# A change to a kernel

A Trainium2 kernel in raw Bass. Each change is traced through the code before it is run; then its result is given, and at the end why.

## The inputs

From the reference program:

~~~python
kernel_name = 'mk_seq_preln_d1_jaxref_r8_418462'
_drawn_inputs = setup_inputs
def setup_inputs(seed: int=0):
    np.random.seed(seed)
    _w = jnp.asarray
    def _L0_attn_setup():
        import jax, jax.numpy as jnp
        import numpy as np
        key = jax.random.key(seed)
        k1, k2, k3 = jax.random.split(key, 3)
        B, S, D, N = (2, 256, 128, 16)
        H = D // N
        x = jax.random.normal(k1, (B, S, D), dtype=jnp.float32)
        W_qkv = jax.random.normal(k2, (N, D, 3 * H), dtype=jnp.float32) / np.sqrt(D).astype(np.float32)
        W_out = jax.random.normal(k3, (N, H, D), dtype=jnp.float32) / np.sqrt(D).astype(np.float32)
        return {'x': x, 'W_qkv': W_qkv, 'W_out': W_out}
    _L0_attn_in = _L0_attn_setup()
    def _L0_ffn_setup():
        import jax, jax.numpy as jnp
        import numpy as np
        E, K = (8, 2)
        B, S, H, F = (2, 256, 128, 512)
        EPS = 1e-12
        def _expert_ffn(xf, Wi_e, bi_e, Wg_e, bg_e, Wo_e, bo_e, g_e, b_e):
            h = jax.nn.gelu(xf @ Wi_e + bi_e, approximate=False) * jax.nn.sigmoid(xf @ Wg_e + bg_e)
            r = xf + (h @ Wo_e + bo_e)
            mu = jnp.mean(r, axis=-1, keepdims=True)
            var = jnp.mean(jnp.square(r - mu), axis=-1, keepdims=True)
            return (r - mu) * jax.lax.rsqrt(var + EPS) * g_e + b_e
        key = jax.random.key(seed)
        ks = jax.random.split(key, 8)
        s = 0.02
        return {'x': jax.random.normal(ks[0], (B, S, H), jnp.float32), 'Wr': jax.random.normal(ks[1], (H, E), jnp.float32) * s, 'br': jnp.zeros((E,), jnp.float32), 'Wi': jax.random.normal(ks[2], (E, H, F), jnp.float32) * s, 'bi': jnp.zeros((E, F), jnp.float32), 'Wg': jax.random.normal(ks[3], (E, H, F), jnp.float32) * s, 'bg': jnp.zeros((E, F), jnp.float32), 'Wo': jax.random.normal(ks[4], (E, F, H), jnp.float32) * s, 'bo': jnp.zeros((E, H), jnp.float32), 'gamma': jnp.ones((E, H), jnp.float32), 'beta': jnp.zeros((E, H), jnp.float32)}
    _L0_ffn_in = _L0_ffn_setup()
    _d = {'L0_attn_x': _L0_attn_in['x'], 'L0_attn_W_qkv': _L0_attn_in['W_qkv'], 'L0_attn_W_out': _L0_attn_in['W_out'], 'L0_ffn_Wr': _L0_ffn_in['Wr'], 'L0_ffn_br': _L0_ffn_in['br'], 'L0_ffn_Wi': _L0_ffn_in['Wi'], 'L0_ffn_bi': _L0_ffn_in['bi'], 'L0_ffn_Wg': _L0_ffn_in['Wg'], 'L0_ffn_bg': _L0_ffn_in['bg'], 'L0_ffn_Wo': _L0_ffn_in['Wo'], 'L0_ffn_bo': _L0_ffn_in['bo'], 'L0_ffn_gamma': _L0_ffn_in['gamma'], 'L0_ffn_beta': _L0_ffn_in['beta']}
    _x0 = _d['L0_attn_x']
    _d['L0_attn_x'] = jax.random.normal(jax.random.fold_in(jax.random.key(seed), 1), (16, 512, 128), dtype=_x0.dtype)
    del _x0
    return _d
def setup_inputs(seed=0):
    import zlib
    import numpy as np
    out = dict(_drawn_inputs(seed))
    spreads = {'L0_ffn_br': (0.0, 0.1),
     'L0_ffn_bi': (0.0, 0.8),
     'L0_ffn_bg': (0.0, 0.8),
     'L0_ffn_bo': (0.0, 0.34),
     'L0_ffn_gamma': (1.0, 0.2),
     'L0_ffn_beta': (0.0, 0.1)}
    factors = {'L0_ffn_Wi': 5.908, 'L0_ffn_Wg': 8.0, 'L0_ffn_Wo': 5.387}
    for name, (base, spread) in spreads.items():
        noise = np.random.default_rng([zlib.crc32(name.encode()), seed]).standard_normal(out[name].shape)
        drawn = base * np.exp(spread * noise) if base else spread * noise
        out[name] = jnp.asarray(drawn.astype(out[name].dtype))
    for name, factor in factors.items():
        out[name] = (out[name] * factor).astype(out[name].dtype)
    return out
~~~

## The kernel

This version passes the check below. Parts that the changes do not touch are left out, as marked.

~~~python
import concourse.bass as bass
from concourse import mybir
from contextlib import ExitStack
def attention_and_routed_experts(nc, x, w_qkv, w_out, wr, br, wi, bi, wg, bg, wo, bo, gamma, beta, out,
                                 BATCHES=16):
    F32, F32R, BF16, I32 = mybir.dt.float32, mybir.dt.float32r, mybir.dt.bfloat16, mybir.dt.int32
    ALU, ACT, AX = mybir.AluOpType, mybir.ActivationFunctionType, mybir.AxisListType
    B, S, D = x.shape
    NH, _, HD3 = w_qkv.shape
    HD = HD3 // 3
    E, _, F = wi.shape
    P = 128
    NT = S // P
    G = 4
    NG = NH // G
    GROUPS_ALL = BATCHES * NG
    R = 32
    TERMS = 3
    C = TERMS + 1
    MROW = TERMS
    SCALE = float(HD) ** -0.5
    LN_EPS, EXPERT_EPS = 1e-5, 1e-12
    MASK = -1e10
    ctx = ExitStack()
    with ctx:
        part = ctx
        def sb(name, shape, dt=F32):
            return part.enter_context(nc.sbuf_tensor(name, shape, dt))
        def pb(name, shape, dt=F32):
            return part.enter_context(nc.psum_tensor(name, shape, dt))
        def sem(name):
            return ctx.enter_context(nc.semaphore(name))
        xn2_d = nc.dram_tensor("xn2_scratch", (BATCHES * S, D), F32).ap()
        q_d = nc.dram_tensor("q_scratch", (NH * HD, C, S), F32).ap()
        k_d = nc.dram_tensor("k_scratch", (NH * HD, C, S), F32).ap()
        max_d = nc.dram_tensor("max_scratch", (2, P, R), F32).ap()
        att_d = nc.dram_tensor("att_scratch", (2, 2, NH, S // HD, 4 * HD), F32).ap()
        ident = sb("ident", [P, P])
        ones_mat = sb("ones_mat", [P, P])
        identb = sb("identb", [P, P], BF16)
        maskneg = sb("maskneg", [P, P], BF16)
        wq = sb("wq", [P, P])
        wk = sb("wk", [P, P])
        wv = sb("wv", [P, P])
        wout = sb("wout", [P, D])
        wsum = sb("wsum", [P, NG, 2, HD])
        minus_half = sb("minus_half", [P, 2 * NT])
        wr_sb = sb("wr_sb", [P, E])
# ... lines 49 to 56 left out
        nmean = sb("nmean", [P, NT])
        xn = sb("xn", [P, NT, D])
        xnT = sb("xnT", [P, S])
        q_hi = sb("q_hi", [P, S], F32R)
        q_lo = sb("q_lo", [P, S], F32R)
        k_hi = sb("k_hi", [P, S], F32R)
        k_lo = sb("k_lo", [P, S], F32R)
        q_stack = sb("q_stack", [P, NG, S], F32R)
        k_pad = sb("k_pad", [P, NH, S], F32R)
        v_aug = sb("v_aug", [P, 2, NT, NH, R])
        neg_max = sb("neg_max", [P, 2, R], F32R)
        neg_maxT = sb("neg_maxT", [P, 2, R])
        PT_OFF = [0, 512, 1024, 896]
        PT_COLS = 1280
        probs = sb("probs", [P, 2, G, PT_COLS])
        o_t = sb("o_t", [P, S // R, R])
        r_den = sb("r_den", [P, 2, HD])
        r_scale = sb("r_scale", [P, 2, HD])
# ... lines 75 to 82 left out
        sa = pb("sa", [P, 2, 2, S])
# ... lines 84 to 97 left out
        zT_done, logits_done = sem("zT_done"), sem("logits_done")
        qk_stored = sem("qk_stored")
        stacked = [sem(f"stacked{g}") for g in range(NG)]
        max_stored = sem("max_stored")
        max_landed = [sem(f"max_landed{g}") for g in range(NG)]
        sa_written, sa_read = sem("sa_written"), sem("sa_read")
        maxT_done = sem("maxT_done")
        st_written, exp_done, masked = sem("st_written"), sem("exp_done"), sem("masked")
        pv_written, pv_read = sem("pv_written"), sem("pv_read")
        rden_done, rscale_done, on_done = sem("rden_done"), sem("rscale_done"), sem("on_done")
        on_stored = [sem(f"on_stored{k}") for k in range(2)]
        att_loaded, x1_done, xn2_stored = sem("att_loaded"), sem("x1_done"), sem("xn2_stored")
        NA, NB_ = 2 * NT, 3 * G
        HEAD_OF = (2, 3, 0, 1)
        SLOT = {
            0: "mT SR A0 B0 PV0 B1 A1 B2 AR XL A2 B3 PV1 B4 A3 B5 V A4 B6 PV2 B7 A5 B8 PV3 B9 out A6 B10 OT RC A7 B11 ON",
            1: "mT SR A0 B0 PV0 B1 A1 B2 A2 B3 PV1 B4 A3 B5 A4 B6 PV2 B7 ln2 A5 B8 PV3 B9 rs2 A6 B10 OT RC A7 B11 zn ON",
            2: "mT SR A0 B0 PV0 B1 A1 B2 zT A2 B3 PV1 B4 A3 B5 ln A4 B6 PV2 B7 LG A5 B8 PV3 B9 rs1 A6 B10 LGa OT RC A7 B11 xn ON",
            3: "mT SR A0 B0 PV0 B1 A1 B2 xT A2 B3 PV1 B4 A3 B5 Q A4 B6 Ql PV2 B7 A5 B8 K PV3 B9 A6 B10 Kl ST OT RC A7 B11 ON",
        }
        AHEAD = {"SR": 4, "A": 3, "mT": 2, "B": 1, "PV": 0, "OT": 0, "RC": 0, "ON": 0}
        BATCH_OF = {"ln": 2, "rs1": 2, "xn": 2, "xT": 2, "Q": 2, "Ql": 2, "K": 2, "Kl": 2, "ST": 2, "V": 1, "XL": 0,
                    "AR": -1, "out": -1, "ln2": -1, "rs2": -1, "zn": -1, "zT": -1, "LG": -1, "LGa": -1}
        FIRST = "ln rs1 xn xT Q Ql K Kl ST SR0 SR1 SR2 SR3 V"
        LAST = "AR out ln2 rs2 zn zT LG LGa"
        def schedule():
            for token in FIRST.split():
                kind = token if token in BATCH_OF else token.rstrip("0123456789")
                yield kind, 0, int(token[len(kind):] or 0)
            for s in range(-3, GROUPS_ALL):
                for token in SLOT[s % NG].split():
                    kind = token if token in BATCH_OF else token.rstrip("0123456789")
                    if kind in AHEAD:
                        n = s + AHEAD[kind]
# ... lines 132 to 139 left out
        ORDER = list(schedule())
        MISC_USERS = ("xT", "Q", "K", "V", "zT", "LG")
        MISC_ORDER = [(kind, n) for kind, _, n in ORDER if kind in MISC_USERS]
        def misc_use(kind, b):
            return MISC_ORDER.index((kind, b)) + 1
        block = attention.enter_context(nc.Block())
        @block.sync
        def _(sp):
            def load_row(b):
                sp.dma_start(x_row[:, :, :], x[b, :, :].rearrange("(i p) d -> p i d", p=P)).then_inc(x_loaded, 16)
            def stack(b):
                if b > 0:
                    for g in range(NG):
                        sp.wait_ge(stacked[g], 16 * (1 + G) * b)
                for half, (hi, lo, to, terms) in enumerate(((q_hi, q_lo, q_d, (0, 1, 0)), (k_hi, k_lo, k_d, (0, 0, 1)))):
                    sp.wait_ge(hi_done, 2 * b + half + 1)
                    sp.wait_ge(lo_done, 2 * b + half + 1)
                    for c in range(TERMS):
                        sp.dma_start(to[:, c, :], (hi, lo)[terms[c]][:, :].bitcast(F32)).then_inc(qk_stored, 16)
            def load_group(n):
                b, g = n // NG, n % NG
                sp.wait_ge(qk_stored, 16 * 2 * TERMS * (b + 1))
                if b > 0:
                    sp.wait_ge(st_written, NB_ * (n - NG + 1))
                sp.dma_start(q_stack[:, g, :].bitcast(F32), q_d.rearrange("m c s -> (m c) s")[P * g:P * g + P, :])\
                    .then_inc(stacked[g], 16)
                for j in range(G):
                    sp.dma_start(k_pad[R * j:R * j + R, G * g + j, :].bitcast(F32),
                                 k_d.rearrange("m c s -> (m c) s")[P * g + R * j:P * g + R * j + R, :])\
                        .then_inc(stacked[g], 16)
            load_row(0)
# ... lines 171 to 175 left out
            sp.dma_start(wr_sb[:, :], wr).then_inc(w_loaded, 16)
            sp.dma_start(br_bc[:, :], br.rearrange("(a e) -> a e", a=1).broadcast_to([P, E])).then_inc(w_loaded, 16)
            sp.wait_ge(consts, 2)
            for fill, to in ((q_lo, q_d), (k_lo, k_d)):
                sp.dma_start(to[:, MROW, :], fill[:, :].bitcast(F32)).then_inc(rows_filled, 16)
            sp.wait_ge(rows_filled, 32)
            for kind, _, n in ORDER:
                if kind == "ST":
                    stack(n)
                elif kind == "SR":
                    load_group(n)
                elif kind == "xT" and n + 1 < BATCHES:
                    sp.wait_ge(ln1_done, n + 1)
                    load_row(n + 1)
                elif kind == "XL":
                    sp.dma_start(x_all[:, n * NT:(n + 1) * NT, :],
                                 x[n, :, :].rearrange("(p t) d -> p t d", t=NT)).then_inc(x_all_loaded[n % 2], 16)
                elif kind == "mT":
                    g = n % NG
                    sp.wait_ge(maxT_done, n + 1)
                    if n >= 2:
                        sp.wait_ge(max_landed[(n - 2) % NG], 16 * G * ((n - 2) // NG + 1))
                    sp.dma_start(max_d[n % 2, :, :], neg_maxT[:, n % 2, :]).then_inc(max_stored, 16)
                    sp.wait_ge(max_stored, 16 * (n + 1))
                    by_u = max_d[n % 2, :, :].rearrange("(u m) r -> m u r", m=R)
                    for j in range(G):
                        sp.dma_start(q_stack[R * j + MROW:R * j + MROW + 1, g, :].bitcast(F32)
                                     .rearrange("p (i u r) -> p i u r", i=NT, r=R),
                                     by_u[NT * j:NT * j + NT, :, :].unsqueeze(0)).then_inc(max_landed[g], 16)
                elif kind == "ON":
                    b, g = n // NG, n % NG
                    sp.wait_ge(on_done, n + 1)
                    if g == 0 and b >= 2:
                        sp.wait_ge(att_loaded, 16 * 2 * (b - 1))
                    sp.dma_start(att_d[b % 2, :, G * g:G * g + G, :, :]
                                 .rearrange("mm j (r u) f -> (j r) mm (u f)", u=2),
                                 o_n[:, n % 2, :, :, :].rearrange("p mm h m -> p mm (h m)"))\
                        .then_inc(on_stored[n % 2], 16)
                elif kind == "AR":
                    for stored in on_stored:
                        sp.wait_ge(stored, 16 * 2 * (n + 1))
# ... lines 217 to 227 left out
        def _(pool):
            n_ = 0
            def c_(ins):
                nonlocal n_
                n_ += 1
                ins.then_inc(const_a, 1)
                pool.wait_ge(const_a, n_)
# ... lines 235 to 245 left out
            def inverse_deviation(b, var_done, rstd_done, rs_):
                pool.wait_ge(var_done, b + 1)
                pool.tensor_tensor(rs_[:, :], rs_[:, :], minus_half[:, 0:NT], ALU.pow).then_inc(rstd_done, 1)
            def normalise(b, dst, src, rstd_done, rs_, nm_, ready):
                pool.wait_ge(rstd_done, b + 1)
                for i in range(NT):
                    last = pool.tensor_scalar(dst[:, i, :], src(i), nm_[:, i:i + 1], rs_[:, i:i + 1],
                                              ALU.add, ALU.mult)
                last.then_inc(ready, 1)
            for kind, k, n in ORDER:
# ... lines 256 to 259 left out
                elif kind == "xn":
                    if n > 0:
                        pool.wait_ge(misc_written, misc_use("xT", n - 1))
                    pool.wait_ge(nmean1_done, n + 1)
                    normalise(n, xn, lambda i: x_row[:, i, :], rstd1_done, rstd, nmean, ln1_done)
# ... lines 265 to 289 left out
                elif kind == "zn":
                    if n > 0:
                        pool.wait_ge(xn2_stored, 16 * n)
                        pool.wait_ge(misc_written, misc_use("zT", n - 1))
                    pool.wait_ge(nmean2_done, n + 1)
                    normalise(n, xn2, lambda i: x_all[:, n * NT + i, :], rstd2_done, rstd2, nmean2, ln2_done)
        @block.tensor
        def _(pe):
            def misc_free(kind, b):
                at = misc_use(kind, b) - 1
                if at:
                    before, b_ = MISC_ORDER[at - 1]
                    done, count = {"xT": (xT_done, b_ + 1), "Q": (lo_done, 2 * b_ + 1), "K": (lo_done, 2 * b_ + 2),
                                   "V": (vaug_done, b_ + 1), "zT": (zT_done, b_ + 1),
                                   "LG": (logits_done, b_ + 1)}[before]
                    pe.wait_ge(done, count)
            def transposes(src):
                for i in range(NT):
                    last = nc.tensor.transpose(misc[:, i * P:(i + 1) * P], src(i), ident[:, :])
                last.then_inc(misc_written, 1)
            def a_step(n, s):
                i, pair, g = NT - 1 - s // 2, s % 2, n % NG
                if s == 0:
                    pe.wait_ge(stacked[g], 16 * (1 + G) * (n // NG + 1))
                if n > 0 or s >= 2:
                    pe.wait_ge(sa_read, NA * n + s - 1)
                width = max(2 * P, P * (i + 1))
                for h in range(2):
                    nc.tensor.matmul(sa[:, s % 2, h, 0:width], q_stack[:, g, i * P:(i + 1) * P],
                                     k_pad[:, G * g + 2 * pair + h, 0:width], start=True, stop=True)
                for h in range(2):
                    last = nc.tensor.matmul(sa[:, s % 2, h, i * P:(i + 1) * P], identb[:, :], maskneg[:, :],
                                            start=False, stop=True, skip_group_check=True)
                last.then_inc(sa_written, 1)
            def b_step(n, t):
                third, j, g = t // G, HEAD_OF[t % G], n % NG
                if t == 0:
                    pe.wait_ge(max_landed[g], 16 * G * (n // NG + 1))
                if n > 0 or t >= 2:
                    pe.wait_ge(exp_done, NB_ * n + t - 1)
                for kk, at, w in ([(0, 0, 512)], [(1, 0, 384)], [(3, 0, 256), (2, 256, 256)])[third]:
                    last = nc.tensor.matmul(st[:, t % 2, at:at + w], k_pad[:, G * g + j, kk * P:(kk + 1) * P],
                                            q_stack[:, g, S - w:S], start=True, stop=True)
                last.then_inc(st_written, 1)
            def pv_part(n, kk):
                b, g = n // NG, n % NG
                if kk < 3:
                    pe.wait_ge(masked, NB_ * n + G * (kk + 1))
                if kk == 0:
                    pe.wait_ge(vaug_done, b + 1)
                    pe.wait_ge(pv_read, n)
                for j in range(G):
                    w = S - kk * P
                    last = nc.tensor.matmul(pv[R * j:R * j + R, kk * P:S], v_aug[:, b % 2, kk, G * g + j, :],
                                            probs[:, n % 2, j, PT_OFF[kk]:PT_OFF[kk] + w],
                                            start=(kk == 0), stop=True, skip_group_check=True)
                if kk == NT - 1:
                    last.then_inc(pv_written, 1)
            pe.wait_ge(consts, 2)
            pe.wait_ge(w_loaded, 16 * 6)
            nc.tensor.matmul(st[:, 0, 0:D], ones_mat[:, :], wout[:, :], start=True, stop=True).then_inc(wsum_written, 1)
            pe.wait_ge(wsum_done, 1)
            for kind, k, n in ORDER:
                if kind == "A":
                    a_step(n, k)
                elif kind == "B":
                    b_step(n, k)
                elif kind == "PV":
                    pv_part(n, k)
                elif kind == "xT":
                    misc_free("xT", n)
                    pe.wait_ge(ln1_done, n + 1)
                    transposes(lambda i: xn[:, i, :])
                elif kind in ("Q", "K"):
                    misc_free(kind, n)
                    pe.wait_ge(xT_done, n + 1)
                    nc.tensor.matmul(misc[:, :], (wq if kind == "Q" else wk)[:, :], xnT[:, :],
                                     start=True, stop=True).then_inc(misc_written, 1)
                elif kind == "V":
# ... lines 369 to 384 left out
        def _(act):
            act.wait_ge(consts, 2)
            for kind, k, n in ORDER:
                if kind == "xT":
                    act.wait_ge(misc_written, misc_use("xT", n))
                    if n > 0:
                        act.wait_ge(misc_written, misc_use("V", n - 1))
                    nc.scalar.activation(xnT[:, :], misc[:, :], ACT.Copy).then_inc(xT_done, 1)
                elif kind in ("Q", "K"):
                    if kind == "Q" and n > 0:
                        act.wait_ge(qk_stored, 16 * 2 * TERMS * n)
                    act.wait_ge(misc_written, misc_use(kind, n))
                    dst, scale = (q_hi, SCALE) if kind == "Q" else (k_hi, 1.0)
                    nc.scalar.activation(dst[:, :], misc[:, :], ACT.Copy, scale=scale).then_inc(hi_done, 1)
                elif kind == "V":
                    act.wait_ge(misc_written, misc_use("V", n))
                    if n >= 2:
                        act.wait_ge(pv_written, NG * (n - 1))
                    nc.scalar.activation(v_aug[:, n % 2, :, :, 0:HD],
                                         misc[:, :].rearrange("p (i n h) -> p i n h", i=NT, h=HD),
                                         ACT.Copy).then_inc(vaug_done, 1)
                elif kind == "B":
                    third, j = k // G, HEAD_OF[k % G]
                    if k == 0 and n >= 2:
                        act.wait_ge(pv_written, n - 1)
                    act.wait_ge(st_written, NB_ * n + k + 1)
                    lo, w, at = ((0, 512, 0), (512, 384, 0), (896, 384, 128))[third]
                    nc.scalar.activation(probs[:, n % 2, j, lo:lo + w], st[:, k % 2, at:at + w],
                                         ACT.Exp).then_inc(exp_done, 1)
                elif kind == "zT":
                    act.wait_ge(misc_written, misc_use("zT", n))
                    nc.scalar.activation(xn2T[:, :], misc[:, :], ACT.Copy).then_inc(zT_done, 1)
        @block.vector
        def _(dve):
            V = nc.vector
            chain = 0
            def link(ins):
                nonlocal chain
                chain += 1
                ins.then_inc(stats_chain, 1)
                dve.wait_ge(stats_chain, chain)
            def statistics(src, st_, mv_, rs_, nm_, nmean_done, var_done):
                for i in range(NT):
                    last = V.bn_stats(st_[:, i, :], src(i))
                link(last)
                for i in range(NT):
                    last = V.bn_aggr(mv_[:, i, :], st_[:, i, :])
                link(last)
                V.tensor_scalar(rs_[:, :], mv_[:, :, 1], LN_EPS, None, ALU.add).then_inc(var_done, 1)
                V.tensor_scalar(nm_[:, :], mv_[:, :, 0], -1.0, None, ALU.mult).then_inc(nmean_done, 1)
            V.memset(q_lo[:, :].bitcast(F32), 0.0)
            V.memset(k_lo[:, :].bitcast(F32), 1.0)
            V.memset(neg_max[:, :, :].bitcast(F32), 0.0)
            V.memset(k_pad[:, :, :].bitcast(F32), 0.0)
            V.memset(v_aug[:, :, :, :, :], 0.0).then_inc(v_zero, 1)
            dve.wait_ge(v_zero, 1)
            V.memset(v_aug[:, :, :, :, HD:HD + 1], 1.0).then_inc(consts, 1)
            dve.wait_ge(consts, 2)
            dve.wait_ge(wsum_written, 1)
            for j in range(G):
                rows = slice(R * j, R * j + R)
                src = st[rows, 0, 0:D].rearrange("p (g j m) -> p g j m", g=NG, j=G)[:, :, j, :]
                for mm in range(2):
                    last = V.tensor_copy(wsum[rows, :, mm, :], src)
            last.then_inc(wsum_done, 1)
            for kind, k, n in ORDER:
                if kind == "ln":
# ... lines 452 to 454 left out
                    statistics(lambda i: x_row[:, i, :], stats, mv, rstd, nmean, nmean1_done, var1_done)
                elif kind in ("Ql", "Kl"):
                    hi, lo, scale = (q_hi, q_lo, SCALE) if kind == "Ql" else (k_hi, k_lo, 1.0)
                    if n == 0:
                        dve.wait_ge(rows_filled, 32)
                    dve.wait_ge(hi_done, 2 * n + (1 if kind == "Ql" else 2))
                    V.scalar_tensor_tensor(lo[:, :], misc[:, :], scale, hi[:, :].bitcast(F32),
                                           ALU.mult, ALU.subtract).then_inc(lo_done, 1)
                elif kind == "A":
                    i, pair = NT - 1 - k // 2, k % 2
                    dve.wait_ge(sa_written, NA * n + k + 1)
                    V.tensor_reduce(neg_max[:, n % 2, 0:G * NT].rearrange("p (j i) -> p j i", i=NT)
                                    [:, 2 * pair:2 * pair + 2, i],
                                    sa[:, k % 2, :, 0:(i + 1) * P], AX.X, ALU.max, negate=True).then_inc(sa_read, 1)
                elif kind == "mT":
                    dve.wait_ge(sa_read, NA * (n + 1))
                    if n >= 2:
                        dve.wait_ge(max_stored, 16 * (n - 1))
                    V.transpose(neg_maxT[:, n % 2, :], neg_max[:, n % 2, :].bitcast(F32)).then_inc(maxT_done, 1)
                elif kind == "OT":
                    dve.wait_ge(pv_written, n + 1)
                    if n > 0:
                        dve.wait_ge(on_done, n)
                    V.transpose(o_t[:, :, :].rearrange("p m c -> p (m c)"), pv[:, :]).then_inc(pv_read, 1)
                elif kind == "RC":
                    dve.wait_ge(pv_read, n + 1)
                    if n > 0:
# ... lines 482 to 489 left out
                elif kind == "LGa":
                    dve.wait_ge(misc_written, misc_use("LG", n))
                    V.tensor_tensor(logits_all[:, n * NT:(n + 1) * NT, :],
                                    misc[:, 0:NT * E].rearrange("p (i e) -> p i e", i=NT),
# ... lines 494 to 498 left out
        def wait_apart(eng, sem_, value):
            if not isinstance(value, int):
                value = eng.to_reg(value)
                eng.wait_ge(consts, 2)
            eng.wait_ge(sem_, value)
        TT = BATCHES * NT
        NTOK = TT * P
        UNROLL = 8
        BR = 2 * P
        BLOCKS = -(-(TT + E - 1) // UNROLL) * UNROLL
        TILES = 2 * BLOCKS
        FC = F // P
        BIG = 2.0 * E
        OH, NOH = 4, 4
        y2_d = nc.dram_tensor("y2_scratch", (2 * NTOK + TILES * P, D), F32).ap()
# ... lines 514 to 615 left out
            def c_(ins):
                nonlocal n
                n += 1
                ins.then_inc(r_const, 1)
                pool.wait_ge(r_const, n)
            def iota(dst, width, step, base_, mult):
                c_(pool.iota(iota_i[:, 0:width], pattern=[[step, width]], base=base_, channel_multiplier=mult))
                c_(pool.tensor_copy(dst, iota_i[:, 0:width]))
# ... lines 624 to 660 left out
        @block.scalar
        def _(act):
            act.wait_ge(shifted_done, 1)
            nc.scalar.activation(ex[:, :, :], shifted[:, :, :], ACT.Exp).then_inc(exp_ready, 1)
            def high_part(k):
                m, e = k // E, k % E
                act.wait_ge(stage_loaded[k % 4], 16 * (k // 4 + 1))
                nc.scalar.activation(w_hi[m][:, e * F:(e + 1) * F], stage[:, k % 4, :],
                                     ACT.Copy).then_inc(w_hi_done, 1)
# ... lines 670 to 672 left out
            with act.Fori(0, 2 * TT // (NOH * OH)) as t:
                for u in range(NOH):
                    act.wait_ge(onehot_done, NOH * t + (u + 1))
                    for j in range(OH):
                        last = nc.scalar.activation(one_v[:, u, j, :], one_s[:, u, j, :], ACT.Copy,
# ... lines 678 to 680 left out
        def _(pe):
# ... lines 682 to 687 left out
            nc.tensor.matmul(counts_ps[:, 0, :], upper[:, :], rhs, start=True, stop=True)
            nc.tensor.matmul(counts_ps[:, 1, :], onesb[:, :], rhs, start=True, stop=True).then_inc(counts_done, 1)
            pe.wait_ge(table_zero, 1)
            for u in range(NOH):
# ... lines 692 to 701 left out
        def _(dve):
            V = nc.vector
            n = 0
            def link(ins):
                nonlocal n
                n += 1
                ins.then_inc(r_chain, 1)
                dve.wait_ge(r_chain, n)
            def over_e(ap):
                return ap.unsqueeze(2).broadcast_to([P, TT, E])
            ie = iota_e[:, :].unsqueeze(1).broadcast_to([P, TT, E])
# ... lines 713 to 798 left out
        NX, NR = 8, 4
        NY = 4
# ... lines 801 to 833 left out
        def rounds(s, u, n):
            return 32 * (s // n + 1) if isinstance(s, int) else (s - u % n) * (32 // n) + 32
        def stages(eng, stage_fns):
            most = max(lag for lag, _ in stage_fns)
            def step(s, u):
                for lag, fn in stage_fns:
                    if isinstance(s, int) and not 0 <= s - lag < BLOCKS:
                        continue
                    fn(s - lag, (u - lag) % UNROLL)
# ... lines 843 to 852 left out
        def expert_registers(eng, name):
            regs = [eng.alloc_register(f"{name}_expert{u}") for u in range(UNROLL)]
            def load(s, u):
                eng.reg_load(regs[u], expert[0:1, bass.ds(s, 1)])
            return load, lambda u: eng.snap(regs[u], min_val=0, max_val=E - 1)
        def before(s, n):
            return isinstance(s, int) and s < n
        @block.gpsimd
        def _(pool):
            def gather(s, u):
                wait_apart(pool, idx_done, s + 1)
                for h in range(2):
                    pool.indirect_dma_start(xg[:, u, h, :], None, xn2_d[0:NTOK, :],
                                            bass.IndirectOffsetOnAxis(from_row[:, u, h:h + 1], 0))\
                        .then_inc(gathered[u], 16)
            def deviation(s, u):
                pool.wait_ge(ve_done, s + 1)
                r = u % NR
                pool.tensor_tensor(inv_dev[:, r, :], inv_dev[:, r, :], minus_half[:, 0:2],
                                   ALU.pow).then_inc(dev_done, 1)
            def scatter(s, u):
                wait_apart(pool, z_done, s + 1)
                for h in range(2):
                    pool.indirect_dma_start(y2_d, bass.IndirectOffsetOnAxis(to_row[:, u % NR, h:h + 1], 0),
                                            z[:, u % NR, h, :], None).then_inc(scattered[u % NR], 16)
# ... lines 878 to 883 left out
            def transpose_x(s, u):
                pe.wait_ge(gathered[u], rounds(s, u, NX))
                if not before(s, 1):
                    pe.wait_ge(xlo_done, s)
                for h in range(2):
                    last = nc.tensor.transpose(xt_ps[:, h * P:(h + 1) * P], xg[:, u, h, :], ident[:, :])
                last.then_inc(xt_written, 1)
# ... lines 891 to 922 left out
            def gamma_beta(s, u):
                e = expert_of(u)
                if not before(s, 1):
                    pe.wait_ge(z_done, s)
                nc.tensor.matmul(gb_ps[:, :], b_sel[:, bass.ds(e * P, P)], b_stack[:, D:3 * D],
                                 start=True, stop=True).then_inc(gb_written, 1)
            stages(pe, [(0, up_projections), (0, load_expert), (1, down), (-2, transpose_x), (2, gamma_beta)])
        @block.scalar
        def _(act):
            load_expert, expert_of = expert_registers(act, "act")
            def copy_weights(s, u):
                e = expert_of(u)
                if not before(s, 2):
                    act.wait_ge(up_written, 4 * s - 4)
                nc.scalar.activation(w_cur[:, u % 2, 0, :], w_hi[0][:, bass.ds(e * F, F)], ACT.Copy)
                nc.scalar.activation(w_cur[:, u % 2, 1, :], w_lo[0][:, bass.ds(e * F, F)],
                                     ACT.Copy).then_inc(wi_copied, 1)
            def activations(s, u):
                if not before(s, 2):
                    act.wait_ge(hid_done, 2 * s - 2)
                for bank in range(4):
                    m = bank % 2
                    act.wait_ge(up_written, 4 * s + (bank + 1))
                    for half in range(2):
                        c = 2 * (bank // 2) + half
# ... lines 948 to 954 left out
            def high_x(s, u):
                act.wait_ge(xt_written, s + 1)
                if not before(s, 2):
                    act.wait_ge(up_written, 4 * s - 4)
                nc.scalar.activation(xt_hi[:, u % 2, :], xt_ps[:, :], ACT.Copy).then_inc(xhi_done, 1)
            stages(act, [(-1, copy_weights), (0, activations), (-2, load_expert), (-2, high_x)])
        @block.vector
        def _(dve):
            V = nc.vector
            load_expert, expert_of = expert_registers(dve, "dve")
            def copy_weights(s, u):
                e = expert_of(u)
                if not before(s, 2):
                    dve.wait_ge(up_read, 4 * s - 4)
                V.tensor_copy(b_cur[:, u % 2, :, :], b_up[:, :, bass.ds(e * FC, FC)])
                V.tensor_copy(w_cur[:, u % 2, 2, :], w_hi[1][:, bass.ds(e * F, F)])
                V.tensor_copy(w_cur[:, u % 2, 3, :], w_lo[1][:, bass.ds(e * F, F)]).then_inc(wg_copied, 1)
            def product(s, u):
                if not before(s, 2):
                    dve.wait_ge(y_written, s - 1)
                for half in range(2):
                    dve.wait_ge(up_read, 4 * s + (2 * half + 2))
                    c = slice(2 * half, 2 * half + 2)
                    V.scalar_tensor_tensor(hid[:, u % 2, c, :], gate[:, u % 2, c, :], 1.0, gelu[:, u % 2, c, :],
                                           ALU.add, ALU.mult).then_inc(hid_done, 1)
            def low_x(s, u):
                dve.wait_ge(xhi_done, s + 1)
                if not before(s, 2):
                    dve.wait_ge(up_written, 4 * s - 4)
                V.tensor_tensor(xt_lo[:, u % 2, :], xt_ps[:, :], xt_hi[:, u % 2, :].bitcast(F32),
                                ALU.subtract).then_inc(xlo_done, 1)
            def take_rows(s, u):
                V.tensor_copy(from_row[:, u, :], table[:, bass.ds(2 * s, 2), 0]).then_inc(idx_done, 1)
            def residual(s, u):
                dve.wait_ge(gathered[u], rounds(s, u, NX))
                dve.wait_ge(y_written, s + 1)
                for h in range(2):
                    last = V.scalar_tensor_tensor(res[:, u % NR, h, :], y_ps[h][:, :], 0.5, xg[:, u, h, :],
                                                  ALU.mult, ALU.add)
                last.then_inc(res_done, 1)
            def statistics(s, u):
                wait_apart(dve, res_done, s + 1)
                for h in range(2):
                    last = V.bn_stats(st6[:, u % 2, h, :], res[:, u % NR, h, :])
                last.then_inc(x_chain, 1)
            def mean_and_variance(s, u):
                wait_apart(dve, x_chain, 2 * s + 1)
                for h in range(2):
                    last = V.bn_aggr(mean_var[:, u % NR, h, :], st6[:, u % 2, h, :])
                last.then_inc(x_chain, 1)
            def add_epsilon(s, u):
                dve.wait_ge(x_chain, 2 * s + 2)
                V.tensor_scalar(inv_dev[:, u % NR, :], mean_var[:, u % NR, :, 1], EXPERT_EPS, None, ALU.add)\
                    .then_inc(ve_done, 1)
            def scale(s, u):
                r = u % NR
                if not before(s, NR):
                    dve.wait_ge(scattered[r], rounds(s, u, NR) - 32)
                V.tensor_copy(to_row[:, r, :], table[:, bass.ds(2 * s, 2), 1])
                dve.wait_ge(gb_written, s + 1)
                for h in range(2):
                    last = V.scalar_tensor_tensor(z[:, r, h, :], res[:, r, h, :], mean_var[:, r, h, 0:1],
                                                  gb_ps[:, 0:D], ALU.subtract, ALU.mult)
                last.then_inc(z_chain, 1)
            def shift(s, u):
                r = u % NR
                dve.wait_ge(z_chain, s + 1)
                dve.wait_ge(dev_done, s + 1)
                for h in range(2):
                    last = V.scalar_tensor_tensor(z[:, r, h, :], z[:, r, h, :], inv_dev[:, r, h:h + 1],
                                                  gb_ps[:, D:2 * D], ALU.mult, ALU.add)
                last.then_inc(z_done, 1)
# ... lines 1027 to 1031 left out
        GROUPS = TT // NT
        @block2.sync
        def _(sp):
            y2_v = y2_d[0:2 * NTOK, :].rearrange("(g i p c) d -> g p i (c d)", p=P, i=NT, c=2)
            for g in range(GROUPS):
                if g >= NY:
                    sp.wait_ge(comb_done, g - NY + 1)
                sp.dma_start(y2[:, g % NY, :, :], y2_v[g, :, :, :]).then_inc(comb_loaded[g % NY], 16)
        @block2.scalar
        def _(act):
            out_v = out.rearrange("b (p t) d -> b p t d", t=NT)
            for g in range(GROUPS):
                act.wait_ge(comb_done, g + 1)
                act.dma_start(out_v[g, :, :, :], x_all[:, g * NT:(g + 1) * NT, :]).then_inc(out_stored, 16)
            act.wait_ge(out_stored, 16 * GROUPS)
        @block2.vector
        def _(dve):
            for g in range(GROUPS):
                dve.wait_ge(comb_loaded[g % NY], 16 * (g // NY + 1))
                for c in range(2):
                    for t in range(g * NT, (g + 1) * NT):
                        last = nc.vector.scalar_tensor_tensor(
                            x_all[:, t, :], y2[:, g % NY, t % NT, c * D:(c + 1) * D], weight[:, t, c:c + 1],
                            x_all[:, t, :], ALU.mult, ALU.add)
                    if c == 0:
                        last.then_inc(c_chain, 1)
                        dve.wait_ge(c_chain, g + 1)
                last.then_inc(comb_done, 1)
_INS = ["L0_attn_x", "L0_attn_W_qkv", "L0_attn_W_out", "L0_ffn_Wr", "L0_ffn_br", "L0_ffn_Wi", "L0_ffn_bi",
        "L0_ffn_Wg", "L0_ffn_bg", "L0_ffn_Wo", "L0_ffn_bo", "L0_ffn_gamma", "L0_ffn_beta"]
def kernel(**inputs):
# ... lines 1063 to 1068 left out
    for name in _INS:
        a = _np.ascontiguousarray(inputs[name])
        arrays[name] = a
        args.append(nc.dram_tensor(name, a.shape, _mybir.dt.from_np(a.dtype), kind="ExternalInput").ap())
    shape = arrays["L0_attn_x"].shape
    out = nc.dram_tensor("out", shape, _mybir.dt.float32, kind="ExternalOutput").ap()
# ... lines 1075 to 1078 left out
~~~

## The check

Each version is built for the chip and then run in the instruction-level simulator with its race detector on. The run must end, and the outputs must be finite and agree with the reference within bounds. A version can fail by a data race, a semaphore race, a deadlock, NaN or inf, wrong values, a read of memory that it has not written, or a refusal by the build. The simulator fills memory that was never written with NaN and refuses most reads of bytes that still belong to an earlier tile.

## Change 1, to the kernel above

~~~diff
--- before.py
+++ after.py
@@ -33,7 +33,7 @@
         xn2_d = nc.dram_tensor("xn2_scratch", (BATCHES * S, D), F32).ap()
         q_d = nc.dram_tensor("q_scratch", (NH * HD, C, S), F32).ap()
         k_d = nc.dram_tensor("k_scratch", (NH * HD, C, S), F32).ap()
-        max_d = nc.dram_tensor("max_scratch", (2, P, R), F32).ap()
+        max_d = nc.dram_tensor("max_scratch", (2, G, S), F32).ap()
         att_d = nc.dram_tensor("att_scratch", (2, 2, NH, S // HD, 4 * HD), F32).ap()
         ident = sb("ident", [P, P])
         ones_mat = sb("ones_mat", [P, P])
@@ -64,8 +64,8 @@
         q_stack = sb("q_stack", [P, NG, S], F32R)
         k_pad = sb("k_pad", [P, NH, S], F32R)
         v_aug = sb("v_aug", [P, 2, NT, NH, R])
-        neg_max = sb("neg_max", [P, 2, R], F32R)
-        neg_maxT = sb("neg_maxT", [P, 2, R])
+        neg_max = sb("neg_max", [P, 2, G, NT], F32R)
+        neg_maxT = sb("neg_maxT", [G * NT, 2, P])
         PT_OFF = [0, 512, 1024, 896]
         PT_COLS = 1280
         probs = sb("probs", [P, 2, G, PT_COLS])
@@ -101,7 +101,7 @@
         max_stored = sem("max_stored")
         max_landed = [sem(f"max_landed{g}") for g in range(NG)]
         sa_written, sa_read = sem("sa_written"), sem("sa_read")
-        maxT_done = sem("maxT_done")
+        maxT_written, maxT_done = sem("maxT_written"), sem("maxT_done")
         st_written, exp_done, masked = sem("st_written"), sem("exp_done"), sem("masked")
         pv_written, pv_read = sem("pv_written"), sem("pv_read")
         rden_done, rscale_done, on_done = sem("rden_done"), sem("rscale_done"), sem("on_done")
@@ -110,12 +110,12 @@
         NA, NB_ = 2 * NT, 3 * G
         HEAD_OF = (2, 3, 0, 1)
         SLOT = {
-            0: "mT SR A0 B0 PV0 B1 A1 B2 AR XL A2 B3 PV1 B4 A3 B5 V A4 B6 PV2 B7 A5 B8 PV3 B9 out A6 B10 OT RC A7 B11 ON",
-            1: "mT SR A0 B0 PV0 B1 A1 B2 A2 B3 PV1 B4 A3 B5 A4 B6 PV2 B7 ln2 A5 B8 PV3 B9 rs2 A6 B10 OT RC A7 B11 zn ON",
-            2: "mT SR A0 B0 PV0 B1 A1 B2 zT A2 B3 PV1 B4 A3 B5 ln A4 B6 PV2 B7 LG A5 B8 PV3 B9 rs1 A6 B10 LGa OT RC A7 B11 xn ON",
-            3: "mT SR A0 B0 PV0 B1 A1 B2 xT A2 B3 PV1 B4 A3 B5 Q A4 B6 Ql PV2 B7 A5 B8 K PV3 B9 A6 B10 Kl ST OT RC A7 B11 ON",
+            0: "SR A0 B0 PV0 B1 A1 B2 mT mE A2 B3 PV1 mW AR XL B4 A3 B5 V A4 B6 PV2 B7 A5 B8 PV3 B9 out A6 B10 mR OT RC A7 B11 ON",
+            1: "SR A0 B0 PV0 B1 A1 B2 mT mE A2 B3 PV1 mW B4 A3 B5 A4 B6 PV2 B7 ln2 A5 mR B8 PV3 B9 rs2 A6 B10 OT RC A7 B11 zn ON",
+            2: "SR A0 B0 PV0 B1 A1 B2 zT mT mE A2 B3 PV1 mW B4 A3 B5 ln A4 B6 PV2 B7 LG A5 mR B8 PV3 B9 rs1 A6 B10 LGa OT RC A7 B11 xn ON",
+            3: "SR A0 B0 PV0 B1 A1 B2 xT mT mE A2 B3 PV1 mW B4 A3 B5 Q A4 B6 Ql PV2 B7 A5 mR B8 K PV3 B9 A6 B10 Kl ST OT RC A7 B11 ON",
         }
-        AHEAD = {"SR": 4, "A": 3, "mT": 2, "B": 1, "PV": 0, "OT": 0, "RC": 0, "ON": 0}
+        AHEAD = {"SR": 4, "A": 3, "mT": 2, "mE": 2, "mW": 2, "mR": 2, "B": 1, "PV": 0, "OT": 0, "RC": 0, "ON": 0}
         BATCH_OF = {"ln": 2, "rs1": 2, "xn": 2, "xT": 2, "Q": 2, "Ql": 2, "K": 2, "Kl": 2, "ST": 2, "V": 1, "XL": 0,
                     "AR": -1, "out": -1, "ln2": -1, "rs2": -1, "zn": -1, "zT": -1, "LG": -1, "LGa": -1}
         FIRST = "ln rs1 xn xT Q Ql K Kl ST SR0 SR1 SR2 SR3 V"
@@ -151,14 +151,16 @@
                 if b > 0:
                     for g in range(NG):
                         sp.wait_ge(stacked[g], 16 * (1 + G) * b)
-                for half, (hi, lo, to, terms) in enumerate(((q_hi, q_lo, q_d, (0, 1, 0)), (k_hi, k_lo, k_d, (0, 0, 1)))):
+                for half, (hi, lo, to, hi_rows, lo_row) in enumerate(((q_hi, q_lo, q_d, slice(0, 3, 2), 1),
+                                                                      (k_hi, k_lo, k_d, slice(0, 2), 2))):
                     sp.wait_ge(hi_done, 2 * b + half + 1)
                     sp.wait_ge(lo_done, 2 * b + half + 1)
-                    for c in range(TERMS):
-                        sp.dma_start(to[:, c, :], (hi, lo)[terms[c]][:, :].bitcast(F32)).then_inc(qk_stored, 16)
+                    sp.dma_start(to[:, hi_rows, :], hi[:, :].bitcast(F32).unsqueeze(1).broadcast_to([P, 2, S]))\
+                        .then_inc(qk_stored, 16)
+                    sp.dma_start(to[:, lo_row, :], lo[:, :].bitcast(F32)).then_inc(qk_stored, 16)
             def load_group(n):
                 b, g = n // NG, n % NG
-                sp.wait_ge(qk_stored, 16 * 2 * TERMS * (b + 1))
+                sp.wait_ge(qk_stored, 16 * 4 * (b + 1))
                 if b > 0:
                     sp.wait_ge(st_written, NB_ * (n - NG + 1))
                 sp.dma_start(q_stack[:, g, :].bitcast(F32), q_d.rearrange("m c s -> (m c) s")[P * g:P * g + P, :])\
@@ -190,18 +192,16 @@
                 elif kind == "XL":
                     sp.dma_start(x_all[:, n * NT:(n + 1) * NT, :],
                                  x[n, :, :].rearrange("(p t) d -> p t d", t=NT)).then_inc(x_all_loaded[n % 2], 16)
-                elif kind == "mT":
-                    g = n % NG
+                elif kind == "mW":
                     sp.wait_ge(maxT_done, n + 1)
                     if n >= 2:
-                        sp.wait_ge(max_landed[(n - 2) % NG], 16 * G * ((n - 2) // NG + 1))
-                    sp.dma_start(max_d[n % 2, :, :], neg_maxT[:, n % 2, :]).then_inc(max_stored, 16)
+                        sp.wait_ge(max_landed[(n - 2) % NG], 16 * ((n - 2) // NG + 1))
+                    sp.dma_start(max_d[n % 2, :, :].rearrange("j (i q) -> (j i) q", i=NT), neg_maxT[:, n % 2, :])\
+                        .then_inc(max_stored, 16)
+                elif kind == "mR":
                     sp.wait_ge(max_stored, 16 * (n + 1))
-                    by_u = max_d[n % 2, :, :].rearrange("(u m) r -> m u r", m=R)
-                    for j in range(G):
-                        sp.dma_start(q_stack[R * j + MROW:R * j + MROW + 1, g, :].bitcast(F32)
-                                     .rearrange("p (i u r) -> p i u r", i=NT, r=R),
-                                     by_u[NT * j:NT * j + NT, :, :].unsqueeze(0)).then_inc(max_landed[g], 16)
+                    sp.dma_start(q_stack[MROW::R, n % NG, :].bitcast(F32), max_d[n % 2, :, :])\
+                        .then_inc(max_landed[n % NG], 16)
                 elif kind == "ON":
                     b, g = n // NG, n % NG
                     sp.wait_ge(on_done, n + 1)
@@ -324,7 +324,7 @@
             def b_step(n, t):
                 third, j, g = t // G, HEAD_OF[t % G], n % NG
                 if t == 0:
-                    pe.wait_ge(max_landed[g], 16 * G * (n // NG + 1))
+                    pe.wait_ge(max_landed[g], 16 * (n // NG + 1))
                 if n > 0 or t >= 2:
                     pe.wait_ge(exp_done, NB_ * n + t - 1)
                 for kk, at, w in ([(0, 0, 512)], [(1, 0, 384)], [(3, 0, 256), (2, 256, 256)])[third]:
@@ -356,6 +356,11 @@
                     b_step(n, k)
                 elif kind == "PV":
                     pv_part(n, k)
+                elif kind == "mT":
+                    pe.wait_ge(sa_read, NA * (n + 1) + (1 if n + 1 < GROUPS_ALL else 0))
+                    nc.tensor.transpose(sa[0:G * NT, 0, 1, S - P:S],
+                                        neg_max[:, n % 2, :, :].bitcast(F32).rearrange("p j i -> p (j i)"),
+                                        ident[:, :]).then_inc(maxT_written, 1)
                 elif kind == "xT":
                     misc_free("xT", n)
                     pe.wait_ge(ln1_done, n + 1)
@@ -392,7 +397,7 @@
                     nc.scalar.activation(xnT[:, :], misc[:, :], ACT.Copy).then_inc(xT_done, 1)
                 elif kind in ("Q", "K"):
                     if kind == "Q" and n > 0:
-                        act.wait_ge(qk_stored, 16 * 2 * TERMS * n)
+                        act.wait_ge(qk_stored, 16 * 4 * n)
                     act.wait_ge(misc_written, misc_use(kind, n))
                     dst, scale = (q_hi, SCALE) if kind == "Q" else (k_hi, 1.0)
                     nc.scalar.activation(dst[:, :], misc[:, :], ACT.Copy, scale=scale).then_inc(hi_done, 1)
@@ -434,7 +439,6 @@
                 V.tensor_scalar(nm_[:, :], mv_[:, :, 0], -1.0, None, ALU.mult).then_inc(nmean_done, 1)
             V.memset(q_lo[:, :].bitcast(F32), 0.0)
             V.memset(k_lo[:, :].bitcast(F32), 1.0)
-            V.memset(neg_max[:, :, :].bitcast(F32), 0.0)
             V.memset(k_pad[:, :, :].bitcast(F32), 0.0)
             V.memset(v_aug[:, :, :, :, :], 0.0).then_inc(v_zero, 1)
             dve.wait_ge(v_zero, 1)
@@ -463,14 +467,15 @@
                 elif kind == "A":
                     i, pair = NT - 1 - k // 2, k % 2
                     dve.wait_ge(sa_written, NA * n + k + 1)
-                    V.tensor_reduce(neg_max[:, n % 2, 0:G * NT].rearrange("p (j i) -> p j i", i=NT)
-                                    [:, 2 * pair:2 * pair + 2, i],
+                    V.tensor_reduce(neg_max[:, n % 2, 2 * pair:2 * pair + 2, i],
                                     sa[:, k % 2, :, 0:(i + 1) * P], AX.X, ALU.max, negate=True).then_inc(sa_read, 1)
-                elif kind == "mT":
-                    dve.wait_ge(sa_read, NA * (n + 1))
+                elif kind == "mE":
+                    dve.wait_ge(maxT_written, n + 1)
+                    if n + 1 < GROUPS_ALL:
+                        dve.wait_ge(sa_written, NA * (n + 1) + 3)
                     if n >= 2:
                         dve.wait_ge(max_stored, 16 * (n - 1))
-                    V.transpose(neg_maxT[:, n % 2, :], neg_max[:, n % 2, :].bitcast(F32)).then_inc(maxT_done, 1)
+                    V.tensor_copy(neg_maxT[:, n % 2, :], sa[0:G * NT, 0, 1, S - P:S]).then_inc(maxT_done, 1)
                 elif kind == "OT":
                     dve.wait_ge(pv_written, n + 1)
                     if n > 0:
~~~

### Trace

1. Hunks in order.
 - `max_d` becomes (2, 4, 512).
 - `neg_max` becomes [128, 2, 4, 4] F32R, and `neg_maxT` becomes [16, 2, 128].
 - Semaphore `maxT_written` is new.
 - SLOT: `mT` moves after B2. `mE` follows it, then `mW` after PV1 and `mR` late. All have AHEAD 2.
 - `stack`: one broadcast DMA for the hi rows and one for lo. `qk_stored` gets 4 increments of 16 per batch, and its waits are rewritten.
 - SP: `mW` stores to DRAM, and `mR` makes one DMA into `q_stack[MROW::R, g, :]`. `max_landed` gets 16 per group.
 - PE: `mT` transposes into `sa[0:16, 0, 1, 384:512]`.
 - ACT: the `qk_stored` wait changes.
 - DVE: the `neg_max` memset goes, the reduce destination is re-indexed, and `mE` copies from PSUM.

2. Sizes. `neg_max` goes from 256 to 128 bytes per partition and `neg_maxT` from 256 to 1024: net +640 bytes, small. One semaphore is added.

3. Stack rows. Old q terms (0,1,0) put hi in c=0,2 and lo in c=1; `slice(0, 3, 2)` gives 0 and 2, `lo_row` 1. Old k terms (0,0,1) put hi in 0,1 and lo in 2; `slice(0, 2)` and 2 match. The hi source is [128, 2, 512] with a zero step in the middle and partitions in dim 0. The Trainium skill's DMA page allows a repeated source, and the destination names each element once. Row 3 is still filled by `rows_filled`.

4. Counts for `qk_stored`. Two halves times two DMAs is 4. Batch 0 reaches 64, and `load_group` waits 64·(b+1). ACT for Q at n=1 waits 64, so q_hi and k_hi are free. DVE writes q_lo only after `hi_done`, which follows that ACT wait, so q_lo and k_lo are covered too. No printed wait keeps the old 6.

5. Values of the maxima. Step (k, h) covers head j = 2·pair + h and query tile i; the reduce writes `neg_max[:, n % 2, 2*pair:2*pair+2, i]`, shape [128, 2], against a [128, 2, w] input reduced over X. The eight steps fill all 16 columns, so is the removed memset missed? No: the transpose reads exactly those 16. The transposed row is 4j+i, column q. `"j (i q) -> (j i) q"` puts it at max_d[j, 128i+q], and `mR` sends row j to partition 32j+3, column 128i+q. The old code wrote the same place.

6. Transpose operands. Input [128, 16] F32 by bitcast, `ident` [128, 128] F32, output [16, 128] F32 in PSUM, 512 bytes within one bank. `ident` is covered by PE's `consts` wait. `sa` per partition is four 2 KiB banks; [0, 1] is the second one.

7. PE `mT` for m=0 runs in slot s=-2, where A works on group 1. PE order is A0(1), A1(1), mT(0), A2(1). The wait is `sa_read` ≥ 8+1 = 9: eight reads of group 0 complete `neg_max`, and the ninth frees sa buffer 0 after A0(1). The DVE may still be reducing A1(1), in buffer 1, other banks. No collision. Middle, m=30: the wait is 249 = 8·31+1, same meaning. Last, m=63: no group 64, so the wait is 512 and every reduce is over.

8. Does A2(1) destroy the transposed data before `mE` reads it? A2 has i=2, width 384, columns 0 to 383; the transpose is in 384 to 511. A2's `start=True` clears the bank's written-bits but not the data (the Trainium skill's PSUM page). The passing B step already depends on this: the two `start=True` matmuls of the last third share one bank, and ACT reads columns 128 to 511 afterwards. Data survives.

9. Does `mE` collide with A2 in the same bank and quadrant? `mE` waits `sa_written` ≥ 8(m+1)+3, for m=0 eleven, which is A2(1)'s final matmul. The next PE write to that bank is A4(1), waiting `sa_read` ≥ 8+3 = 11, the increment of the DVE's A2 reduce, queued behind `mE` on a strict FIFO engine whose next op starts after its pipeline empties. A3 uses buffer 1. Closed. The columns themselves are next overwritten by A0(2), waiting `sa_read` ≥ 15. For m=63 no A step remains.

10. `mE` waits for something later in ORDER, so is there a cycle? PE between mT(0) and A2(1) has nothing else. A2(1) waits `sa_read` ≥ 9, already met at mT. Nothing PE needs for A2 lies behind `mE`. In slots 2 and 3, zT and xT stand before mT and rely on earlier stages. No cycle.

11. WAR on `neg_max[n%2]`: group 2's reduce writes slot 0 after `mE`(0), which waited `maxT_written` ≥ 1. WAR on `neg_maxT`: `mE`(2) waits `max_stored` ≥ 16, store 0 done. Store n is always followed by SP's wait for 16(n+1) in `mR` before store n+1, so the increments cannot mix.

12. `max_d`: `mW`(2) waits `max_landed[0]` ≥ 16, the read by `mR`(0). `mW`(6) waits `max_landed[0]` ≥ 32, from `mR`(4). `mR`(n) waits its store. B(0) waits `max_landed[0]` ≥ 16 and B(4) waits 32, one DMA per group. Good.

13. q_stack row 3: A(n) must see the filled zeros. `mR`(n) follows `maxT_done`, hence all A(n) matmuls, which themselves waited for `stacked[g]`; so it comes after the group load too. The next load into that g waits for `st_written` of group n, beyond B(n). Ordered both ways.

14. SP progress. `mW`(s+2) waits for the DVE after A2 of the slot. `mR`(s+2) sits before slot s+1's B0, which needs it. Between them in slot 0 stand AR and XL; AR needs `on_stored` from ON items in earlier slots. ON(s) and ST follow. SR(s+4) needs B(s), done in slot s-1. No SP wait depends on a later SP item.

15. Is `q_stack[MROW::R, ...]` legal? It is a DMA destination of 4 partitions stepping 32 rows, entirely in dim 0, where the skill says the DGE takes partitions. The one-row step rule is for compute engines. The Trainium skill does not say whether a dim-0 step of 32 rows is refused for a DMA, so a small doubt remains. `neg_maxT[:, n % 2, :]` is written by VectorE from PSUM to SBUF, legal.

16. The `schedule` guard is partly left out; the new tokens parse as before through `rstrip` and AHEAD, with no batch entry. No fault is found. The riskiest access is the DVE read of `sa[0:16, 0, 1, S - P:S]` in the bank that A2 writes. `dve.wait_ge(sa_written, NA * (n + 1) + 3)` closes one side, and the A4 wait on `sa_read` closes the other. The forecast is a pass.

Verdict before the run: it passes the check (chance of passing: 88 in 100).

### Result

The version passed the check. It also gave the right result on a Trainium2 chip.

## Why change 1 passed

A near version failed with a data race:

~~~text
PsumBankConflict: PSUM bank conflict (core 0): DVE READ(sa) and the earlier PE WRITE(sa) both use PSUM bank 1, partitions 0-31, and nothing orders them: the earlier instruction is PE instruction #56 and engine DVE is only synchronized with PE instructions through #55.
Prior Instruction I-3616 :  PE Matmult wait:S[sa_read]>=9 out=[dt.float32@sa_set+896:[[2048, 16], [1, 128]]] in=[dt.float32@ident_set:[[128, 128], [1, 128]], dt.float32@neg_max_set:[[32, 128], [1, 16]]] start_tensor_calc=True stop_tensor_calc=True is_transpose=True tile_size=(128, 32) tile_position=(0, 0)  update:S[maxT_written]++1
[cut]
~~~

From that version to this one (the hunks that bear on the fault; one other is left out):

~~~diff
--- before.py
+++ after.py
@@ -111,10 +111,10 @@
         HEAD_OF = (2, 3, 0, 1)
         SLOT = {
-            0: "SR A0 B0 PV0 B1 A1 B2 A2 mT B3 PV1 mW AR XL B4 A3 B5 V A4 B6 PV2 B7 A5 B8 PV3 B9 out A6 B10 mR OT RC A7 B11 ON",
-            1: "SR A0 B0 PV0 B1 A1 B2 A2 mT B3 PV1 mW B4 A3 B5 A4 B6 PV2 B7 ln2 A5 mR B8 PV3 B9 rs2 A6 B10 OT RC A7 B11 zn ON",
-            2: "SR A0 B0 PV0 B1 A1 B2 zT A2 mT B3 PV1 mW B4 A3 B5 ln A4 B6 PV2 B7 LG A5 mR B8 PV3 B9 rs1 A6 B10 LGa OT RC A7 B11 xn ON",
-            3: "SR A0 B0 PV0 B1 A1 B2 xT A2 mT B3 PV1 mW B4 A3 B5 Q A4 B6 Ql PV2 B7 A5 mR B8 K PV3 B9 A6 B10 Kl ST OT RC A7 B11 ON",
+            0: "SR A0 B0 PV0 B1 A1 B2 mT mE A2 B3 PV1 mW AR XL B4 A3 B5 V A4 B6 PV2 B7 A5 B8 PV3 B9 out A6 B10 mR OT RC A7 B11 ON",
+            1: "SR A0 B0 PV0 B1 A1 B2 mT mE A2 B3 PV1 mW B4 A3 B5 A4 B6 PV2 B7 ln2 A5 mR B8 PV3 B9 rs2 A6 B10 OT RC A7 B11 zn ON",
+            2: "SR A0 B0 PV0 B1 A1 B2 zT mT mE A2 B3 PV1 mW B4 A3 B5 ln A4 B6 PV2 B7 LG A5 mR B8 PV3 B9 rs1 A6 B10 LGa OT RC A7 B11 xn ON",
+            3: "SR A0 B0 PV0 B1 A1 B2 xT mT mE A2 B3 PV1 mW B4 A3 B5 Q A4 B6 Ql PV2 B7 A5 mR B8 K PV3 B9 A6 B10 Kl ST OT RC A7 B11 ON",
         }
-        AHEAD = {"SR": 4, "A": 3, "mT": 2, "mW": 2, "mR": 2, "B": 1, "PV": 0, "OT": 0, "RC": 0, "ON": 0}
+        AHEAD = {"SR": 4, "A": 3, "mT": 2, "mE": 2, "mW": 2, "mR": 2, "B": 1, "PV": 0, "OT": 0, "RC": 0, "ON": 0}
         BATCH_OF = {"ln": 2, "rs1": 2, "xn": 2, "xT": 2, "Q": 2, "Ql": 2, "K": 2, "Kl": 2, "ST": 2, "V": 1, "XL": 0,
                     "AR": -1, "out": -1, "ln2": -1, "rs2": -1, "zn": -1, "zT": -1, "LG": -1, "LGa": -1}
@@ -472,6 +470,8 @@
                     V.tensor_reduce(neg_max[:, n % 2, 2 * pair:2 * pair + 2, i],
                                     sa[:, k % 2, :, 0:(i + 1) * P], AX.X, ALU.max, negate=True).then_inc(sa_read, 1)
-                elif kind == "mT":
+                elif kind == "mE":
                     dve.wait_ge(maxT_written, n + 1)
+                    if n + 1 < GROUPS_ALL:
+                        dve.wait_ge(sa_written, NA * (n + 1) + 3)
                     if n >= 2:
                         dve.wait_ge(max_stored, 16 * (n - 1))
~~~

The fragile place is `sa` PSUM bank 1. The transpose writes `sa[0:G * NT, 0, 1, S - P:S]` there, and A0, A2, A4 and A6 use the same bank.

In the near version PE ran A2 before mT, while mT's wait `sa_read>=9` covered only group 0's eight reduces and A0(1)'s. A2(1)'s reduce is the eleventh read. The message says PE's transpose #56 was written while DVE was synchronized only through #55, so the DVE read is likely that reduce.

Here mT stands before A2. At mT the earlier reads of bank 1 are done, and A1's reduce uses buffer 1. `dve.wait_ge(sa_written, NA * (n + 1) + 3)` then holds `mE` until A2's writes are complete (11 for n=0). A2's width 384 leaves columns 384 to 511 alone. A4 waits `sa_read` ≥ 11, raised by A2's reduce, queued behind `mE`.

The rule, that two engines may not use one bank and quadrant unordered, comes from the PSUM page of the Trainium skill and from the message. That omitting only the `sa_written` wait would race is likely, not run.

The trace in hindsight. The forecast was right. Steps 7 to 9 decided it: wait 9 for the transpose, 11 for `mE`, 11 for A4.

Step 9 is false in "whose next op starts after its pipeline empties". The Trainium skill's VectorE page says a next op that is not held starts earlier. The order rests on the queue: `sa_read` reaches 11 only when the reduce after `mE` completes.

The other recounted numbers hold, among them 640 bytes, 249, 512, 15 and 32. The result settles step 15's doubt for this case: the DMA into `q_stack[MROW::R, ...]`, stepping 32 rows in dim 0, built and gave right results on the chip. Steps 14 and 16 rested partly on the left-out part of `schedule`.

To carry over. When a transpose is put into a PSUM bank that other steps reuse, count the semaphore value of each neighbouring read and write of that bank, on both sides of the new write and of its copy-out, even where the columns are disjoint.
